# A change to a kernel

A Trainium2 kernel in raw Bass. Each change is traced through the code before it is run; then its result is given, and at the end why.

## The inputs

From the reference program:

~~~python
kernel_name = 'mk_decoder_postln_d2_seqx_r8_d598a5'
~~~

The reference program's inputs, by name, type and shape:

~~~text
x: float32 [32, 128, 128]
ctx_1024: float32 [32, 128, 128]
L0_attn_Wq: float32 [128, 128]
L0_attn_bq: float32 [128]
L0_attn_Wk: float32 [128, 128]
L0_attn_bk: float32 [128]
L0_attn_Wv: float32 [128, 128]
L0_attn_bv: float32 [128]
L0_attn_Wo: float32 [128, 128]
L0_attn_bo: float32 [128]
L0_attn_dist_scale: float32 []
L0_attn_W1: float32 [128, 512]
L0_attn_b1: float32 [512]
L0_attn_W2: float32 [512, 128]
L0_attn_b2: float32 [128]
L0_attn_ln1_g: float32 [128]
L0_attn_ln1_b: float32 [128]
L0_attn_ln2_g: float32 [128]
L0_attn_ln2_b: float32 [128]
L0_xattn_Wq: float32 [128, 128]
L0_xattn_bq: float32 [128]
L0_xattn_Wk: float32 [128, 128]
L0_xattn_bk: float32 [128]
L0_xattn_Wv: float32 [128, 128]
L0_xattn_bv: float32 [128]
L0_xattn_Wo: float32 [128, 128]
L0_xattn_bo: float32 [128]
L0_ffn_Wg: float32 [8, 128]
L0_ffn_W1: float32 [8, 256, 128]
L0_ffn_b1: float32 [8, 256]
L0_ffn_W2: float32 [8, 256, 128]
L0_ffn_b2: float32 [8, 256]
L0_ffn_W3: float32 [8, 128, 256]
L0_ffn_b3: float32 [8, 128]
L1_attn_w_qkv: float32 [128, 384]
L1_attn_w_proj: float32 [128, 128]
L1_attn_b_proj: float32 [128]
L1_xattn_Wi: float32 [128, 128]
L1_xattn_bi: float32 [128]
L1_xattn_Wg: float32 [128, 128]
L1_xattn_bg: float32 [128]
L1_xattn_A: float32 [128, 128]
L1_xattn_Bm: float32 [128, 128]
L1_xattn_Wo: float32 [128, 128]
L1_xattn_bo: float32 [128]
L1_xattn_decay: float32 [1, 16, 1]
L1_ffn_switch_w: float32 [128, 8]
L1_ffn_switch_b: float32 [8]
L1_ffn_w1: float32 [8, 128, 512]
L1_ffn_b1: float32 [8, 512]
L1_ffn_w2: float32 [8, 512, 128]
L1_ffn_b2: float32 [8, 128]
~~~

## The kernel

This version passes the check below. Parts that the changes do not touch are left out, as marked.

~~~python
from contextlib import ExitStack
import numpy as np
import concourse.bass as bass
from concourse import mybir
F32 = mybir.dt.float32
BF16 = mybir.dt.bfloat16
I32 = mybir.dt.int32
U32 = mybir.dt.uint32
ACT = mybir.ActivationFunctionType
ALU = mybir.AluOpType
AX = mybir.AxisListType
P = 128
BATCH = 32
SLOTS = 4
TURNS = BATCH // SLOTS
# ... lines 16 to 23 left out
EXPERTS = 8
# ... lines 25 to 27 left out
REGION = TOKENS + P
# ... lines 29 to 35 left out
        self.eng, self.sem, self.turn, self.per_turn, self.count = eng, sem, turn, per_turn, 0
    def mark(self, ins):
        ins.then_inc(self.sem, 1)
        self.count += 1
        return self.sem, self.turn * self.per_turn + self.count
# ... lines 41 to 44 left out
LEAD = 8
def give_leads(eng, ctx):
    for sem in ctx.led:
# ... lines 48 to 53 left out
    def sem(self, name, lead=0):
        self.sems.append(self.nc.alloc_semaphore(name))
        if lead:
            self.led.append(self.sems[-1])
        return self.sems[-1]
# ... lines 59 to 61 left out
def stand_alone(eng, c):
    eng.sem_inc(c["stood"], 1)
# ... lines 64 to 67 left out
def repeat(ap, n):
    return ap.unsqueeze(1).to_broadcast([ap.shape[0], n, ap.shape[1]])
# ... lines 70 to 78 left out
ROWS = tuple((n, P) for n in ("a_bv", "a_bo", "a_b2", "ln1_g", "ln1_b", "ln2_g", "ln2_b", "x_bv", "x_bo", "l_bo")) + (
    ("iota8", EXPERTS), ("row_base", EXPERTS), ("gate1_b", EXPERTS), ("iota_tiles", TILES0), ("ds_col", 1))
PARTS = 4
def load_constants(nc, ctx, d):
    c = dict()
    loads = []
    def sb(name, shape, dt=F32):
        return ctx.enter_context(nc.sbuf_tensor("c_" + name, shape, dt))
    def packed(name, members):
        tile, at = sb(name, [P, sum(n for _, n in members)]), 0
# ... lines 89 to 96 left out
    rows, n = packed("rows", ROWS)
# ... lines 98 to 147 left out
def norm_buffers(nc, ctx, tag, c):
    def sb(name, shape):
        return ctx.enter_context(nc.sbuf_tensor(f"{tag}_{name}", shape, F32))
# ... lines 151 to 153 left out
def dve_norm_begin(nc, dve, n, chain, src, src_step, gain=None):
    steps = list(src_step)
    for s in range(SLOTS):
        chain.wait(steps[s])
        steps[s] = chain.mark(nc.vector.bn_stats(n["stats"][s][:], src[s]))
# ... lines 159 to 161 left out
        steps[s] = chain.mark(nc.vector.bn_aggr(n["mv"][:, s, :], n["stats"][s][:]))
# ... lines 163 to 169 left out
def dve_norm_end(nc, dve, n, chain, index, src, steps, dst, offset=None, free=None, done=None):
    steps = list(steps)
    dve.wait_ge(n["rstd_ready"], index + 1)
    for s in range(SLOTS):
        if free:
            free(s)
        if offset:
            chain.wait(steps[s])
# ... lines 178 to 182 left out
        if done is None:
            steps[s] = chain.mark(ins)
        else:
            ins.then_inc(done[0], 1)
            steps[s] = done[0], done[2] + done[1] * SLOTS + (s + 1)
    return steps
def dve_norm(nc, dve, n, chain, index, src, src_step, dst, affine=None, free=None, done=None):
    gain, offset = affine or (None, None)
    steps = dve_norm_begin(nc, dve, n, chain, src, src_step, gain)
    return dve_norm_end(nc, dve, n, chain, index, src, steps, dst, offset, free, done)
def pool_norm(nc, pool, n, c, index):
    pool.wait_ge(n["var_ready"], index + 1)
    nc.gpsimd.tensor_tensor(n["rstd"][:], n["ve"][:], c["minus_half"][:], ALU.pow).then_inc(n["rstd_ready"], 1)
def banks(nc, ctx, tag):
    def by_slot(name):
        return [ctx.enter_context(nc.psum_tensor(f"{tag}_bank_{name}{s}", [P, 512], F32)) for s in range(SLOTS)]
    return dict(x=by_slot("x"), y=by_slot("y"))
LOGITS, COUNTS = 2, 3
def route_buffers(nc, ctx, tag, picks):
    def sb(name, shape, dt=F32):
        return ctx.enter_context(nc.sbuf_tensor(f"{tag}_{name}", shape, dt))
    def sem(name, lead=0):
        return ctx.sem(f"{tag}_{name}", lead)
    return dict(picks=picks, logits=sb("logits", [P, SLOTS, EXPERTS]), top=sb("top", [P, SLOTS, 8]),
                at=sb("at", [P, SLOTS, 8], U32), at_f=sb("at_f", [P, SLOTS, 8]),
# ... lines 208 to 218 stand in the diff
                                start=True, stop=True)
    last.then_inc(r["logits_done"], 1)
def pe_count(nc, pe, r, c, bank, turn):
    pe.wait_ge(r["hot_ready"], turn + 1)
    for s in range(SLOTS + 1):
        out = bank[COUNTS][:, s * EXPERTS:(s + 1) * EXPERTS]
        for before in range(s):
            last = nc.tensor.matmul(out, lhsT=c["ones"][:], rhs=r["any"][:, before, :], start=before == 0,
                                    stop=s == SLOTS and before == s - 1)
        if s < SLOTS:
            nc.tensor.matmul(out, lhsT=c["tri"][:], rhs=r["any"][:, s, :], start=s == 0, stop=True)
    last.then_inc(r["counted"], 1)
def dve_route(nc, dve, r, c, chain, turn, bank, gate_bias, kept):
    picks, taken = r["picks"], kept["taken"]
    wide = [P, SLOTS, EXPERTS]
    def of_turn(big, q):
        return big[:, bass.ds(turn * SLOTS, SLOTS), q:q + 1].rearrange("p n o -> p (n o)")
    dve.wait_ge(r["logits_done"], turn + 1)
    logits = bank[LOGITS][:, 0:SLOTS * EXPERTS].rearrange("p (s e) -> p s e", e=EXPERTS)
    if gate_bias is None:
        step = chain.mark(nc.vector.tensor_copy(r["logits"][:], logits))
    else:
        step = chain.mark(nc.vector.tensor_tensor(r["logits"][:], logits, repeat(gate_bias[:], SLOTS), ALU.add))
    chain.wait(step)
    stand_alone(dve, c)
    steps = [chain.mark(nc.vector.max(r["top"][:, s, :], r["logits"][:, s, :])) for s in range(SLOTS)]
    for s in range(SLOTS):
        chain.wait(steps[s])
        stand_alone(dve, c)
        step = chain.mark(nc.vector.max_index(r["at"][:, s, :], r["top"][:, s, :], r["logits"][:, s, :]))
    nc.vector.tensor_tensor(r["gap"][:], (r["logits"] if picks == 1 else r["top"])[:],
                            r["top"][:, :, 0:1].to_broadcast(wide), ALU.subtract).then_inc(r["gap_ready"], 1)
# ... lines 251 to 253 left out
        step = chain.mark(nc.vector.tensor_tensor(r["hot"][q][:], repeat(c["iota8"][:], SLOTS),
                                                  r["at_f"][:, :, q:q + 1].to_broadcast(wide), ALU.is_equal))
    chain.wait(step)
    if picks == 2:
        nc.vector.tensor_tensor(r["any"][:], r["hot"][0][:], r["hot"][1][:], ALU.add).then_inc(r["hot_ready"], 1)
# ... lines 259 to 262 left out
        step = chain.mark(nc.vector.reduce_sum(r["den"][:], r["ex"][:], AX.X))
    else:
        step = chain.mark(nc.vector.tensor_scalar_add(r["den"][:], r["ex"][:, :, 1], 1.0))
# ... lines 266 to 268 left out
    nc.vector.tensor_copy(of_turn(kept["weights"], 0), r["den"][:])
    if picks == 2:
        nc.vector.tensor_tensor(of_turn(kept["weights"], 1), r["den"][:], r["ex"][:, :, 1], ALU.mult)
    dve.wait_ge(r["counted"], turn + 1)
    counts = bank[COUNTS][:, 0:(SLOTS + 1) * EXPERTS].rearrange("p (s e) -> p s e", e=EXPERTS)
    step = chain.mark(nc.vector.tensor_tensor(r["place"][:], counts[:, 0:SLOTS, :], repeat(taken[:], SLOTS), ALU.add))
    chain.wait(step)
    after = chain.mark(nc.vector.tensor_tensor(taken[:], counts[:, SLOTS, :], taken[:], ALU.add))
    steps = [chain.mark(nc.vector.tensor_tensor(r["put"][q][:], r["hot"][q][:], r["place"][:], ALU.mult))
# ... lines 278 to 280 left out
        step = chain.mark(nc.vector.reduce_sum(of_turn(kept["rows"], q), r["put"][q][:], AX.X))
# ... lines 282 to 284 left out
    nc.vector.tensor_copy(r["row_u"][:], kept["rows"][:, bass.ds(turn * SLOTS, SLOTS), :]).then_inc(r["rows_ready"], 1)
    chain.wait(after)
def act_route(nc, act, r, turn):
    act.wait_ge(r["gap_ready"], turn + 1)
    nc.scalar.activation(r["ex"][:], r["gap"][:], ACT.Exp).then_inc(r["ex_ready"], 1)
# ... lines 290 to 296 left out
def pool_scattered(pool, r, turn):
    for s in range(SLOTS):
        pool.wait_ge(r["scattered"][s], (turn + 1) * (16 * r["picks"]))
        pool.sem_inc(r["rows_free"], 1)
def table_buffers(nc, ctx, kept, tag):
    def sb(name, shape, dt=F32):
        return ctx.enter_context(nc.sbuf_tensor(f"{tag}_{name}", shape, dt))
# ... lines 304 to 315 left out
def write_pads(eng, pad, t, sorted_rows, half):
    eng.wait_ge(t["free_ready"], 1)
    rows = load_registers(eng, t["name"], t["free"][0:1, half * SLOTS:(half + 1) * SLOTS], EXPERTS * REGION - P)
# ... lines 319 to 322 left out
def dve_table(nc, dve, c, kept, t, returned=True):
# ... lines 324 to 335 left out
    step(nc.vector.tensor_tensor(need_f[:], kept["taken"][:], c["row_base"][:], ALU.subtract))
# ... lines 337 to 348 left out
    step(nc.vector.tensor_tensor(weighed[:], past[:], repeat(need[:], tiles), ALU.mult))
    step(nc.vector.reduce_sum(first[:], weighed[:], AX.X))
    step(nc.vector.tensor_tensor(tile[:], tile[:], first[:], ALU.subtract))
    step(nc.vector.tensor_scalar_mul(row[:], expert[:], float(REGION)))
    step(nc.vector.scalar_tensor_tensor(out=row[:], in0=tile[:], scalar=float(P), in1=row[:],
                                        op0=ALU.mult, op1=ALU.add))
# ... lines 355 to 361 left out
    step(nc.vector.scalar_tensor_tensor(out=shift[:], in0=shift[:], scalar=float(P), in1=c["row_base"][:],
                                        op0=ALU.mult, op1=ALU.subtract))
    nc.vector.tensor_copy(jump[:, 0:1], shift[:, 0:1])
    step(nc.vector.tensor_tensor(jump[:, 1:EXPERTS], shift[:, 1:EXPERTS], shift[:, 0:EXPERTS - 1], ALU.subtract))
    rows = kept["rows"][:, 0:BATCH, :].rearrange("p n k -> p (n k)")
    step(nc.vector.tensor_tensor(over[:], bcast(rows, EXPERTS), repeat(c["row_base"][:], n_rows), ALU.is_ge))
    step(nc.vector.tensor_tensor(over[:], over[:], repeat(jump[:], n_rows), ALU.mult))
    step(nc.vector.reduce_sum(moved[:], over[:], AX.X))
    step(nc.vector.tensor_tensor(out_f[:], moved[:], rows, ALU.add))
    nc.vector.memset(kept["weights"][:, BATCH:, :], 0.0)
    nc.vector.memset(kept["out_rows"][:, BATCH:, :], 0)
    step(nc.vector.tensor_copy(kept["out_rows"][:, 0:BATCH, :].rearrange("p n k -> p (n k)"), out_f[:]))
def ring(nc, ctx, name, shape, n, dt=F32):
    return [ctx.enter_context(nc.sbuf_tensor(f"{name}_{k}", shape, dt)) for k in range(n)]
SHIFT = 4
FRAME = 2 * G
# ... lines 378 to 386 stand in the diff
    return (place // G, n, place % G) if 0 <= n < BATCH else None
ENCODE_TICKS = range(-11, FRAME * (BATCH + SHIFT) + 64)
UNIT_NUMBER = {tick: k for k, tick in enumerate(t for t in ENCODE_TICKS if unit_at(t))}
# ... lines 390 to 397 left out
LATE = 4
VEC_TURNS = turns([("bias", 0)] + [use for tick in ENCODE_TICKS for use in (
    ("back0", at(tick, 6)), ("qk_wo1", frame_at(tick, -8, 48)), ("wo0_w2", frame_at(tick, 10, 18)), ("back1", at(tick, 43)),
    ("logits", group_at(tick, 61)), ("counts", group_at(tick, 69))) if use[1] is not None])
ACT_TURNS = turns([("bias", 0)] + [use for tick in ENCODE_TICKS for use in (
    ("mix0_v0", frame_at(tick, 8, -8)), ("x2_x3", at(tick, 27, BATCH + LATE)), ("q1v1", at(tick, 28)),
    ("x_x1_mix1", frame_at(tick, -11, 13, 45)), ("hidden", at(tick, 14))) if use[1] is not None])
def phase_encode(nc, c, d, scr, keep, experts0):
    with Phase(nc) as ctx:
        def sem(name, lead=0):
            return ctx.sem("e_" + name, lead)
        def tiles(name, shape, n=2):
            return ring(nc, ctx, "e_" + name, shape, n)
        def bank(name):
            return ctx.enter_context(nc.psum_tensor(f"e_bank_{name}", [P, 512], F32))
# ... lines 413 to 415 left out
        kept = keep["route0"]
# ... lines 417 to 427 left out
        x2, x3, xT23 = tiles("x2", [P, P]), tiles("x3", [P, P], 10), tiles("x2T_x3T", [P, 2, P], 7)
# ... lines 429 to 434 left out
        vec_written, vec_read, act_written, act_read = sem("vec_written"), sem("vec_read"), sem("act_written"), sem("act_read")
# ... lines 436 to 447 left out
        def _(sp):
            give_leads(sp, ctx)
            def load(n):
                if n >= 4:
                    sp.wait_ge(act_written, ACT_TURNS["x_x1_mix1", n - 6] + 1)
# ... lines 453 to 457 left out
            sp.wait_ge(act_written, ACT_TURNS["x_x1_mix1", -2] + 1)
            load_experts(sp, keep, experts0, d, ("m_wgv", "m_wd", "m_bgv", "m_bd"))
            for tick in ENCODE_TICKS:
                if (n := at(tick, -8)) is not None:
                    sp.wait_ge(act_read, ACT_TURNS["x_x1_mix1", n - 2] + 1)
                    sp.dma_start(dram_tile(scr["ctxT"], n), xc[n % 6][:, P:2 * P]).then_inc(ctx_saved[n % 6], 16)
                    if n + 4 < BATCH:
                        load(n + 4)
                if (n := at(tick, 56)) is not None:
                    sp.wait_ge(x3_ready, n + 1)
                    sp.dma_start(dram_tile(scr["x3"], n), x3[n % 10][:]).then_inc(x3_saved[n % 10], 16)
            write_pads(sp, c["zeros"], table, scr["sorted0"], 0)
# ... lines 470 to 475 left out
        def _(pool):
            def power(kind, n):
                slot = 2 * kind + n % 2
                pool.wait_ge(var_ready[kind], n + 1)
                nc.gpsimd.tensor_tensor(rstd[slot][:], ve[slot][:], c["minus_half"][:, 0:1], ALU.pow).then_inc(rstd_ready[kind], 1)
# ... lines 481 to 486 stand in the diff
                if (n := at(tick, 20)) is not None:
                    power(1, n)
                if (n := at(tick, 51)) is not None:
# ... lines 490 to 492 left out
                if (n := at(tick, -8)) is not None:
                    pool.wait_ge(x_loaded[n % 4], (n // 4) * 32 + 32)
                    if n == 0:
                        pool.wait_ge(vec_read, 1)
                    if n >= 4:
                        pool.wait_ge(vec_read, VEC_TURNS["wo0_w2", n - 3] + 1)
# ... lines 499 to 502 left out
                if (n := at(tick, -6)) is not None:
                    pool.wait_ge(vec_read, VEC_TURNS["qk_wo1", n - 1] + 1)
# ... lines 505 to 507 left out
                if (n := at(tick, 26)) is not None:
                    pool.wait_ge(x2_ready, n + 1)
                    if n >= 4:
                        pool.wait_ge(vec_read, VEC_TURNS["qk_wo1", n + 2] + 1)
                    nc.gpsimd.tensor_tensor(x2_bo[n % 4][:], x2[n % 2][:], bo[:, 1, :], ALU.add).then_inc(x2_bo_ready, 1)
                if (n := at(tick, 13)) is not None:
                    pool.wait_ge(x1_ready, n + 1)
                    if n >= 3:
                        pool.wait_ge(vec_read, VEC_TURNS["wo0_w2", n - 1] + 1)
                    nc.gpsimd.tensor_tensor(x1_b2[n % 3][:], x1[n % 2][:], c["a_b2"][:], ALU.add).then_inc(x1_b2_ready, 1)
                if (n := at(tick, 29)) is not None:
                    if n >= 2:
# ... lines 520 to 536 stand in the diff
                pe.wait_ge(probs_ready, k + 1)
                if k:
                    pe.wait_ge(probs_t_ready, k)
                for j in range(G):
                    last = nc.tensor.transpose(turned_bank[:, j * P:(j + 1) * P], pr[k % 3][:, j, :], c["ident"][:])
                last.then_inc(probs_turned, 1)
            def weigh(att, n, g, k):
                pe.wait_ge(probs_t_ready, k + 1)
                if g == 0:
                    pe.wait_ge(act_read, (ACT_TURNS["q1v1", n] if att else ACT_TURNS["mix0_v0", n - 1]) + 1)
# ... lines 547 to 557 left out
            def window(k, g):
                bank_free(k - G + g)
                nc.tensor.matmul(quad[:, g, :], lhsT=c["ident_bf"][:], rhs=repeat(c["window_bf"][:], G), start=True, stop=False)
# ... lines 561 to 564 left out
            def scores(att, n, k):
                if att:
                    pe.wait_ge(k1_ready, n + 1)
                    pe.wait_ge(act_read, ACT_TURNS["q1v1", n] + 1)
# ... lines 569 to 571 left out
                for g in range(G):
                    rows = slice(32 * g, 32 * g + 32)
# ... lines 574 to 583 left out
            for tick in ENCODE_TICKS:
                place = tick % FRAME
# ... lines 586 to 640 left out
                if (n := at(tick, 6)) is not None:
                    pe.wait_ge(mix_copied, UNIT_NUMBER[8 * n] // G + 1)
                    pe.wait_ge(vec_read, VEC_TURNS["back0", n])
# ... lines 644 to 649 left out
                if (n := at(tick, 43)) is not None:
                    pe.wait_ge(mix_copied, UNIT_NUMBER[8 * n + 36] // G + 1)
                    pe.wait_ge(vec_read, VEC_TURNS["back1", n])
# ... lines 653 to 655 left out
                if (n := at(tick, 28)) is not None:
                    pe.wait_ge(act_read, ACT_TURNS["q1v1", n])
                    nc.tensor.matmul(act_bank[:, 0:P], lhsT=c["x_wq"][:], rhs=xT23[n % 7][:, 0, :], start=True, stop=True)
                    nc.tensor.matmul(act_bank[:, P:2 * P], lhsT=xc[n % 6][:, P:2 * P], rhs=c["x_wv"][:], start=True, stop=True)\
                        .then_inc(act_written, 1)
                if (f := frame_at(tick, -11, 13, 45)) is not None:
                    pe.wait_ge(act_read, ACT_TURNS["x_x1_mix1", f])
# ... lines 663 to 669 left out
                    if (n := at(tick, 45)) is not None:
                        pe.wait_ge(vec_read, VEC_TURNS["back1", n] + 1)
                        last = nc.tensor.transpose(act_bank[:, 3 * P:4 * P], mix[1][:], c["ident"][:])
                    last.then_inc(act_written, 1)
                if (n := at(tick, 14)) is not None:
                    pe.wait_ge(act_read, ACT_TURNS["hidden", n])
                    for k in range(FF1 // P):
# ... lines 677 to 698 stand in the diff
        def _(act):
            def read(name, n):
                act.wait_ge(act_written, ACT_TURNS[name, n] + 1)
            read("bias", 0)
            nc.scalar.activation(bvT[:].rearrange("p a t -> p (a t)"), act_bank[:, 0:2 * P], ACT.Copy).then_inc(act_read, 1)
            act.wait_ge(buffers_set, 2)
            for tick in ENCODE_TICKS:
# ... lines 706 to 721 left out
                if (f := frame_at(tick, 9, -7)) is not None:
                    read("mix0_v0", f)
# ... lines 724 to 728 left out
                    last.then_inc(act_read, 1)
                if (n := at(tick, 27, BATCH + LATE)) is not None:
                    read("x2_x3", n)
                    both = slice(0 if n < BATCH else 1, 2 if n >= LATE else 1)
                    nc.scalar.activation(xT23[n % 7][:, both, :], act_bank[:, 0:2 * P].rearrange("p (a t) -> p a t", t=P)[:, both, :],
                                         ACT.Copy).then_inc(act_read, 1)
                if (n := at(tick, 29)) is not None:
                    read("q1v1", n)
                    nc.scalar.activation(q1[n % 2][:], act_bank[:, 0:P], ACT.Identity, bias=c["x_bq"][:])
                    nc.scalar.activation(va[1][n % 3][:, :, 0:DH], act_bank[:, P:2 * P].rearrange("p (h d) -> p h d", d=DH), ACT.Copy)\
                        .then_inc(act_read, 1)
                if (f := frame_at(tick, -10, 14, 46)) is not None:
                    read("x_x1_mix1", f)
# ... lines 742 to 749 left out
                    last.then_inc(act_read, 1)
                if (n := at(tick, 15)) is not None:
                    read("hidden", n)
                    for k in range(FF1 // P):
                        last = nc.scalar.activation(hid[n % 2][:, k * P:(k + 1) * P], act_bank[:, k * P:(k + 1) * P], ACT.Relu,
                                                    bias=c["a_b1"][:, k:k + 1])
                    last.then_inc(act_read, 1)
                if unit_at(tick - 1):
# ... lines 758 to 765 stand in the diff
        @block.vector
        def _(dve):
            for k in range(3):
# ... lines 769 to 774 stand in the diff
            dve.wait_ge(buffers_set, 1)
            for k in range(3):
                nc.vector.memset(va[0][k][:, :, DH:DH + 1], 1.0)
# ... lines 778 to 781 left out
            def read(name, n):
                dve.wait_ge(vec_written, VEC_TURNS[name, n] + 1)
# ... lines 784 to 796 left out
            def sums(att, n):
                read(f"back{att}", n)
                nc.vector.reciprocal(rs[att][:], vec_bank[:].rearrange("p (h c) -> p h c", c=VC)[:, :, DH]).then_inc(rsum_ready[att], 1)
            def scaled(att, n):
                dve.wait_ge(rsum_ready[att], n + 1)
                if n:
                    dve.wait_ge(act_read, (ACT_TURNS["x_x1_mix1", n + 4] if att else ACT_TURNS["mix0_v0", n]) + 1)
                nc.vector.tensor_tensor(mix[att][:].rearrange("p (h d) -> p h d", d=DH),
# ... lines 805 to 823 stand in the diff
                nc.vector.tensor_tensor(r["gap"][:], r["top"][:], r["top"][:, :, 0:1].to_broadcast(wide), ALU.subtract)\
                    .then_inc(r["gap_ready"], 1)
                chain.wait(step)
                chain.wait(chain.mark(nc.vector.tensor_copy(r["at_f"][:], r["at"][:])))
                for q in range(2):
                    step = chain.mark(nc.vector.tensor_tensor(r["hot"][q][:], repeat(c["iota8"][:], SLOTS),
# ... lines 830 to 862 stand in the diff
            for tick in ENCODE_TICKS:
                if unit_at(tick):
                    (att, n, g), k = unit_at(tick), UNIT_NUMBER[tick]
# ... lines 866 to 869 left out
                    if att or light(tick):
                        nc.vector.tensor_reduce(nmax[k % 4][:], bank, AX.X, ALU.max, negate=True).then_inc(max_ready, 1)
# ... lines 872 to 880 left out
                if (f := frame_at(tick, 11, 19)) is not None:
                    read("wo0_w2", f)
# ... lines 883 to 888 left out
                    last.then_inc(vec_read, 1)
# ... lines 890 to 948 left out
                if (n := at(tick, 55)) is not None:
                    dve.wait_ge(rstd_ready[3], n + 1)
                    if n >= 10:
                        dve.wait_ge(x3_saved[n % 10], n // 10 * 16)
                        dve.wait_ge(r["rows_free"], LEAD + n - 9)
                    nc.vector.tensor_scalar(x3[n % 10][:], sub4[n % 2][:], mv[6 + n % 2][:, 0:1], rstd[6 + n % 2][:],
# ... lines 955 to 962 left out
                    scaled(0, n)
                if (n := at(tick, 23)) is not None:
                    chain.wait(shaped)
# ... lines 966 to 980 stand in the diff
        return ctx.enter_context(nc.sbuf_tensor(name + tag, shape, F32))
    resident = dict(streamed=ring(nc, ctx, "streamed" + tag, [P, FF1 + BLOCKS1], UPS)) if not up else dict(up=sb("up", [P, EXPERTS, FF1]), up_b=sb("up_b", [P, EXPERTS, FF1]))
    return dict(down=sb("down", [P, EXPERTS, down, P]), down_b=sb("down_b", [P, EXPERTS, P]), **resident)
# ... lines 984 to 989 left out
AHEAD = 8
LAG = 2
def phase_experts(nc, c, keep, kept, e, tag, gated, sorted_rows, out_rows, loaded):
    with Phase(nc) as ctx:
        def sb(name, shape, n=SLOTS):
            return ring(nc, ctx, f"{tag}_{name}", shape, n)
        def sem(name):
            return ctx.sem(f"{tag}_{name}")
# ... lines 998 to 1002 left out
        rows, rowsT, pre, h, hT, y = (sb("rows", [P, P], AHEAD), sb("rowsT", [P, P]), sb("pre", [P, FF1]), sb("h", [P, hidden]),
# ... lines 1004 to 1123 left out
def gather_buffers(nc, ctx, tag, picks, sets=1):
    def sb(name, shape, dt=F32):
        return [ctx.enter_context(nc.sbuf_tensor(f"{tag}_{name}{h}", shape, dt)) for h in range(sets)]
    return dict(picks=picks, rows=sb("g_rows", [P, SLOTS, picks], U32), weights=sb("g_weights", [P, SLOTS, picks]),
                y=[[[ctx.enter_context(nc.sbuf_tensor(f"{tag}_g_y{h}_{q}_{s}", [P, P], F32)) for s in range(SLOTS)]
                    for q in range(picks)] for h in range(sets)],
                rows_ready=ctx.sem(f"{tag}_g_rows_ready"),
                gathered=[[ctx.sem(f"{tag}_g_gathered{h}_{s}") for s in range(SLOTS)] for h in range(sets)])
def pool_gather(nc, pool, g, c, kept, turn, src, h=0):
    nc.gpsimd.tensor_copy(g["weights"][h][:], kept["weights"][:, bass.ds(turn * SLOTS, SLOTS), :])
    nc.gpsimd.tensor_copy(g["rows"][h][:], kept["out_rows"][:, bass.ds(turn * SLOTS, SLOTS), :]).then_inc(g["rows_ready"], 1)
    pool.wait_ge(g["rows_ready"], turn + 1)
    stand_alone(pool, c)
    for s in range(SLOTS):
        for q in range(g["picks"]):
            nc.gpsimd.indirect_dma_start(out=g["y"][h][q][s][:], out_offset=None, in_=src,
                                         in_offset=bass.IndirectOffsetOnAxis(ap=g["rows"][h][:, s, q:q + 1], axis=0))\
                .then_inc(g["gathered"][h][s], 16)
def due(tick, offset):
    n, rest = divmod(tick - offset, G)
    return n if rest == 0 and 0 <= n < BATCH else None
# ... lines 1145 to 1150 left out
RING = 12
# ... lines 1152 to 1155 left out
def span_at(tick, offset, first=None, second=None):
# ... lines 1157 to 1164 left out
def recur_buffers(nc, ctx):
    def sb(name, shape):
        return ctx.enter_context(nc.sbuf_tensor("r_" + name, shape, F32))
    return dict(tokens=ctx.enter_context(nc.sbuf_tensor("r_tokens", [P, BATCH], U32)),
                hot=ctx.enter_context(nc.sbuf_tensor("r_hot", [P, SLOTS + 2, EXPERTS], BF16)),
                fade=sb("fade", [P, SPAN // 2]), minus_wa=sb("minus_wa", [P, P]), first_row=sb("first_row", [P, P]),
                below=sb("below", [P, EXPERTS]), pad=sb("pad", [P, ROW1]), first_squares=sb("first_squares", [P, 2, SPAN]),
                mem=[sb(f"mem{k}", [P, SPAN]) for k in range(2)], ctxT=sb("ctxT", [P, BATCH, P]), loaded=nc.alloc_semaphore("recur_loaded"),
# ... lines 1173 to 1184 left out
def phase_decode(nc, c, d, keep, scr, xT_all, experts1, recur):
    with Phase(nc) as ctx:
        def sem(name):
            return ctx.sem("d_" + name)
        def tiles(name, shape, n=2):
            return ring(nc, ctx, "d_" + name, shape, n)
        def bank(name):
            return ctx.enter_context(nc.psum_tensor(f"d_bank_{name}", [P, 512], F32))
# ... lines 1193 to 1196 left out
        x3, sub4, x4, x4T, x4_bo = (tiles("x3", [P, P], 4), tiles("sub4", [P, P]), tiles("x4", [P, P]), tiles("x4T", [P, P]),
# ... lines 1198 to 1225 left out
        def _(sp):
            def load(b):
                if b >= 4:
                    sp.wait_ge(joined4, b - 3)
                sp.dma_start(x3[b % 4][:], dram_tile(scr["x3"], b)).then_inc(x3_loaded[b % 4], 16)
# ... lines 1231 to 1239 left out
        def _(pool):
            def gather(b):
                if b >= 4:
                    pool.wait_ge(joined4, b - 3)
                for q in range(2):
                    nc.gpsimd.indirect_dma_start(out=y[q][b % 4][:], out_offset=None, in_=scr["expert_out0"],
                                                 in_offset=bass.IndirectOffsetOnAxis(ap=route["out_rows"][:, b, q:q + 1], axis=0))\
                        .then_inc(gathered[b % 4], 16)
            for tick in TICKS:
                if (b := due(tick, -6)) is not None:
# ... lines 1250 to 1255 left out
                    nc.gpsimd.tensor_tensor(k_place[b % 2][:], repeat(qk[b % 2][:, 1, :], G), bcast(c["mask_q"][:], P), ALU.mult)\
                        .then_inc(k_ready, 1)
                if (b := due(tick, 11)) is not None:
# ... lines 1259 to 1261 left out
                if (b := due(tick, -13)) is not None:
# ... lines 1263 to 1265 left out
                    nc.gpsimd.tensor_tensor(x4_bo[b % 7][:], x4[b % 2][:], c["l_bo"][:], ALU.add).then_inc(x4_bo_ready, 1)
                if (b := due(tick, -17)) is not None:
                    pool.wait_ge(var4_ready, b + 1)
                    nc.gpsimd.tensor_tensor(rstd[b % 4][:], ve[b % 4][:], c["minus_half"][:, 0:1], ALU.pow)\
# ... lines 1270 to 1276 stand in the diff
            pool.wait_ge(recur["loaded"], RECUR_LOADS)
            for k in range(2):
                part = recur["ctxT"][:, :, k * STEPS:(k + 1) * STEPS]
# ... lines 1280 to 1282 left out
        def _(pe):
            def mask(b, g):
                nc.tensor.matmul(quad[:, g, :], lhsT=c["ident_bf"][:], rhs=repeat(c["causal_bf"][:], G), start=True, stop=False)
            def scores(b):
                pe.wait_ge(k_ready, b + 1)
                for g in range(G):
                    rows = slice(32 * g, 32 * g + 32)
                    last = nc.tensor.matmul(quad[:, g, :], lhsT=qk[b % 2][rows, 0, :],
                                            rhs=k_place[b % 2][rows, :, :].rearrange("p j u -> p (j u)"), start=False, stop=True)
# ... lines 1292 to 1529 left out
def phase_recurrent(nc, c, d, scr, keep, e, xT_all, experts1):
    with Phase(nc) as ctx:
        def sb(name, shape, dt=F32):
            return ctx.enter_context(nc.sbuf_tensor("n_" + name, shape, dt))
        def sem(name):
            return ctx.sem("n_" + name)
# ... lines 1536 to 1539 left out
        kept = keep["route1"]
        states = sb("states", [P, P, BATCH])
        later_squares = sb("squares", [P, SPANS - 2, SPAN])
        fade, minus_wa, first_row, below, pad, tokens, hot, mem = (
# ... lines 1544 to 1552 left out
        raw, logits, gap = sb("raw", [P, SLOTS, EXPERTS]), sb("logits", [P, SLOTS, EXPERTS]), sb("gap", [P, SLOTS, EXPERTS])
        ex, total = sb("ex", [P, SLOTS, EXPERTS]), sb("total", [P, SLOTS])
        top, cand, pick = sb("top", [P, SLOTS]), sb("cand", [P, SLOTS, EXPERTS]), sb("pick", [P, SLOTS])
        counts, place, put = sb("counts", [P, SLOTS + 1, EXPERTS]), sb("place", [P, SLOTS, EXPERTS]), sb("put", [P, SLOTS, EXPERTS])
        row_u = [sb(f"row_u{k}", [P, SLOTS], U32) for k in range(2)]
# ... lines 1558 to 1565 left out
        logits_done, logits_kept, hot_ready, counted, counts_kept, rows_ready = (
            sem(n) for n in ("logits_done", "logits_kept", "hot_ready", "counted", "counts_kept", "rows_ready"))
        gaps_ready, ex_ready, tokens_ready, spare_padded, tabled = (
            sem(n) for n in ("gaps_ready", "ex_ready", "tokens_ready", "spare_padded", "tabled"))
        scattered = [sem(f"scattered{k}") for k in range(RING)]
# ... lines 1571 to 1596 left out
        def _(pool):
            chain = Chain(pool, pool_links, 0, 0)
            def scatter(n):
                i, s = divmod(n, SLOTS)
                if s == 0:
                    pool.wait_ge(rows_ready, i + 1)
                    pool.wait_ge(tokens_ready, i + 1)
                nc.gpsimd.indirect_dma_start(out=scr["sorted1"], in_=x6_rows[:, n % RING, :], in_offset=None,
                                             out_offset=bass.IndirectOffsetOnAxis(ap=row_u[i % 2][:, s:s + 1], axis=0))\
                    .then_inc(scattered[n % RING], 16)
# ... lines 1607 to 1750 left out
        def _(dve):
            chain = Chain(dve, links, 0, 0)
            for tick in TICKS_RECUR:
# ... lines 1754 to 1817 left out
                if (i := quad_at(tick, 37)) is not None:
                    dve.wait_ge(counts_kept, i + 1)
                    placed = chain.mark(nc.vector.tensor_tensor(place[:], counts[:, 0:SLOTS, :], repeat(kept["taken"][:], SLOTS),
                                                                ALU.add))
                    chain.wait(placed)
                    taken = chain.mark(nc.vector.tensor_tensor(kept["taken"][:], counts[:, SLOTS, :], kept["taken"][:], ALU.add))
                    put_step = chain.mark(nc.vector.tensor_tensor(put[:], hot[:, 1:SLOTS + 1, :], place[:], ALU.mult))
                if (i := quad_at(tick, 38)) is not None:
                    rows = kept["rows"][:, i * SLOTS:(i + 1) * SLOTS, 0]
# ... lines 1827 to 1839 left out
def phase_last(nc, c, d, keep, kept, e, sorted_rows, out, loaded):
    with Phase(nc) as ctx:
        def sb(name, shape, n):
            return ring(nc, ctx, f"f_{name}", shape, n)
        def sem(name):
            return ctx.sem(f"f_{name}")
# ... lines 1846 to 1848 left out
        rows, up, up_loaded = sb("rows", [P, ROW1], ROWS_RING), e["streamed"], keep["up_loaded"]
        rowsT, hT, y, sub, x7 = sb("rowsT", [P, P], 4), sb("hT", [P, FF1], 4), sb("y", [P, P], 2), sb("sub", [P, P], 4), sb("x7", [P, P], X7_RING)
        stats, ve, mv, rstd = sb("stats", [P, 6], 2), sb("var_eps", [P, 2], 2), sb("mean_var", [P, 2, 2], 2), sb("rstd", [P, 2], 2)
        rows_loaded, scattered = ([sem(f"{name}{s}") for s in range(n)] for name, n in (
            ("rows_loaded", ROWS_RING), ("scattered", X7_RING)))
# ... lines 1854 to 2032 left out
    rows = np.concatenate([out[k] for k, _ in ROWS])
# ... lines 2034 to 2038 left out
    def sb(name, shape, dt=F32):
        return ctx.enter_context(nc.sbuf_tensor("keep_" + name, shape, dt))
    def routing(tag, picks, tiles):
        return dict(picks=picks, tiles=tiles, weights=sb("weights" + tag, [P, BATCH + SLOTS, picks]),
                     rows=sb("rows" + tag, [P, BATCH + SLOTS, picks]), taken=sb("taken" + tag, [P, EXPERTS]),
                     out_rows=sb("out_rows" + tag, [P, BATCH + SLOTS, picks], U32),
                     tile_expert=sb("tile_expert" + tag, [P, tiles], I32),
                     tile_row=sb("tile_row" + tag, [P, tiles], I32))
# ... lines 2047 to 2051 left out
        keep, scr = keep_buffers(nc, ctx), scratch(nc)
# ... lines 2053 to 2081 left out
~~~

## The check

Each version is built for the chip and then run in the instruction-level simulator with its race detector on. The run must end, and the outputs must be finite and agree with the reference within bounds. A version can fail by a data race, a semaphore race, a deadlock, NaN or inf, wrong values, a read of memory that it has not written, or a refusal by the build. The simulator fills memory that was never written with NaN and refuses most reads of bytes that still belong to an earlier tile.

## Change 1, to the kernel above

~~~diff
--- before.py
+++ after.py
@@ -208,11 +208,11 @@
                 hot=[sb(f"hot{q}", [P, SLOTS, EXPERTS]) for q in range(picks)],
                 any=sb("any", [P, SLOTS, EXPERTS], BF16), place=sb("place", [P, SLOTS, EXPERTS]),
                 put=[sb(f"put{q}", [P, SLOTS, EXPERTS]) for q in range(picks)],
-                row_u=sb("row_u", [P, SLOTS, picks], U32), gap=sb("gap", [P, SLOTS, EXPERTS]),
+                row_u=[sb(f"row_u{k}", [P, SLOTS, picks], U32) for k in range(2)], gap=sb("gap", [P, SLOTS, EXPERTS]),
                 ex=sb("ex", [P, SLOTS, EXPERTS]), den=sb("den", [P, SLOTS]),
                 logits_done=sem("logits_done"), gap_ready=sem("gap_ready"), ex_ready=sem("ex_ready"),
                 hot_ready=sem("hot_ready"), counted=sem("counted"), rows_ready=sem("rows_ready", LEAD),
-                scattered=[sem(f"scattered{s}") for s in range(SLOTS)], rows_free=sem("rows_free", LEAD))
+                scattered=[sem(f"scattered{s}") for s in range(SLOTS + 1)], rows_free=sem("rows_free", LEAD))
 def pe_logits(nc, pe, r, bank, xT, gate):
     for s in range(SLOTS):
         last = nc.tensor.matmul(bank[LOGITS][:, s * EXPERTS:(s + 1) * EXPERTS], lhsT=xT[s], rhs=gate[:],
@@ -378,9 +378,15 @@
 def at(tick, offset, count=BATCH):
     n, rest = divmod(tick - offset, FRAME)
     return n if rest == 0 and 0 <= n < count else None
+GROUP_FIRST = [0] + list(range(SLOTS - 1, BATCH, SLOTS))
+GROUP_SIZE = [b - a for a, b in zip(GROUP_FIRST, GROUP_FIRST[1:] + [BATCH])]
+GROUPS = len(GROUP_SIZE)
 def group_at(tick, offset):
     n = at(tick, offset)
-    return n if n is not None and n % SLOTS == SLOTS - 1 else None
+    ends = [GROUP_FIRST[i] + GROUP_SIZE[i] - 1 for i in range(GROUPS)]
+    return ends.index(n) if n in ends else None
+def groups_with(s, i):
+    return sum(size > s for size in GROUP_SIZE[:i + 1])
 def unit_at(tick):
     frame, place = divmod(tick, FRAME)
     n = frame - SHIFT * (place // G)
@@ -481,6 +487,14 @@
             def by_place(att, n):
                 nc.gpsimd.tensor_tensor(k_place[att][n % 2][:], repeat(qkk[n % 6][:, 1 + att, :], G), bcast(c["mask_q"][:], P), ALU.mult)\
                     .then_inc((k0_ready, k1_ready)[att], 1)
+            def scatter(i, s):
+                if s == 0:
+                    pool.wait_ge(r["rows_ready"], LEAD + i + 1)
+                    stand_alone(pool, c)
+                for q in range(2):
+                    nc.gpsimd.indirect_dma_start(
+                        out=scr["sorted0"], out_offset=bass.IndirectOffsetOnAxis(ap=r["row_u"][i % 2][:, s, q:q + 1], axis=0),
+                        in_=x3[(GROUP_FIRST[i] + s) % 10][:], in_offset=None).then_inc(r["scattered"][s if i < GROUPS - 1 else SLOTS], 16)
             for tick in ENCODE_TICKS:
                 if (n := at(tick, 12)) is not None:
                     power(0, n)
@@ -520,17 +534,21 @@
                         pool.wait_ge(scores_done, UNIT_NUMBER[8 * n + 20] // G + 1)
                     by_place(1, n)
                 for s in range(SLOTS):
-                    if (n := group_at(tick, (74, 78, 82, 86)[s])) is not None:
-                        if s == 0:
-                            pool.wait_ge(r["rows_ready"], LEAD + n // SLOTS + 1)
-                            stand_alone(pool, c)
-                        for q in range(2):
-                            nc.gpsimd.indirect_dma_start(
-                                out=scr["sorted0"], out_offset=bass.IndirectOffsetOnAxis(ap=r["row_u"][:, s, q:q + 1], axis=0),
-                                in_=x3[(n - 3 + s) % 10][:], in_offset=None).then_inc(r["scattered"][s], 16)
-                if (n := group_at(tick, 94)) is not None:
-                    pool_scattered(pool, r, n // SLOTS)
-                    pool.drain()
+                    i = group_at(tick, 74 + 4 * s)
+                    if i is not None and i < GROUPS - 2 and s < GROUP_SIZE[i]:
+                        scatter(i, s)
+                if (i := group_at(tick, 74)) is not None and i >= GROUPS - 2:
+                    for s in range(GROUP_SIZE[i]):
+                        scatter(i, s)
+                if (i := group_at(tick, 94)) is not None:
+                    if i == GROUPS - 1:
+                        pool.wait_ge(r["scattered"][SLOTS], 32)
+                    else:
+                        for s in range(GROUP_SIZE[i]):
+                            pool.wait_ge(r["scattered"][s], groups_with(s, i) * 32)
+                            pool.sem_inc(r["rows_free"], 1)
+                    if i < GROUPS - 2:
+                        pool.drain()
         @block.tensor
         def _(pe):
             def turn(k):
@@ -677,22 +695,23 @@
                         last = nc.tensor.matmul(act_bank[:, k * P:(k + 1) * P], lhsT=c["a_w1"][:, k * P:(k + 1) * P],
                                                 rhs=x1T[n % 2][:], start=True, stop=True)
                     last.then_inc(act_written, 1)
-                if (n := group_at(tick, 61)) is not None:
-                    pe.wait_ge(act_read, ACT_TURNS["x2_x3", n + LATE] + 1)
-                    pe.wait_ge(vec_read, VEC_TURNS["logits", n])
-                    for s in range(SLOTS):
+                if (i := group_at(tick, 61)) is not None:
+                    pe.wait_ge(act_read, ACT_TURNS["x2_x3", GROUP_FIRST[i] + GROUP_SIZE[i] - 1 + LATE] + 1)
+                    pe.wait_ge(vec_read, VEC_TURNS["logits", i])
+                    for s in range(GROUP_SIZE[i]):
                         last = nc.tensor.matmul(vec_bank[:, s * EXPERTS:(s + 1) * EXPERTS],
-                                                lhsT=xT23[(n - 3 + LATE + s) % 7][:, 1, :], rhs=c["gate0"][:], start=True, stop=True)
+                                                lhsT=xT23[(GROUP_FIRST[i] + LATE + s) % 7][:, 1, :], rhs=c["gate0"][:], start=True, stop=True)
                     last.then_inc(vec_written, 1)
-                if (n := group_at(tick, 69)) is not None:
-                    pe.wait_ge(r["hot_ready"], n // SLOTS + 1)
-                    pe.wait_ge(vec_read, VEC_TURNS["counts", n])
-                    for s in range(SLOTS + 1):
+                if (i := group_at(tick, 69)) is not None:
+                    pe.wait_ge(r["hot_ready"], i + 1)
+                    pe.wait_ge(vec_read, VEC_TURNS["counts", i])
+                    size = GROUP_SIZE[i]
+                    for s in range(size + 1):
                         out = vec_bank[:, s * EXPERTS:(s + 1) * EXPERTS]
                         for before in range(s):
                             last = nc.tensor.matmul(out, lhsT=c["ones"][:], rhs=r["any"][:, before, :], start=before == 0,
-                                                    stop=s == SLOTS and before == s - 1)
-                        if s < SLOTS:
+                                                    stop=s == size and before == s - 1)
+                        if s < size:
                             nc.tensor.matmul(out, lhsT=c["tri"][:], rhs=r["any"][:, s, :], start=s == 0, stop=True)
                     last.then_inc(vec_written, 1)
         @block.scalar
@@ -758,8 +777,8 @@
                     k = UNIT_NUMBER[tick - 1]
                     act.wait_ge(probs_turned, k + 1)
                     nc.scalar.activation(pt[k % 2][:], turned_bank[:], ACT.Copy).then_inc(probs_t_ready, 1)
-                if (n := group_at(tick, 67)) is not None:
-                    act_route(nc, act, r, n // SLOTS)
+                if (i := group_at(tick, 67)) is not None:
+                    act_route(nc, act, r, i)
             write_pads(act, c["zeros"], table, scr["sorted0"], 1)
             load_function(nc, c, ACT.Silu)
             pads_written(act, table, 1)
@@ -769,6 +788,8 @@
                 nc.vector.memset(va[0][k][:], 0.0)
                 last = nc.vector.memset(va[1][k][:], 0.0)
             last.then_inc(buffers_set, 1)
+            for k in ("top", "at"):
+                nc.vector.memset(r[k][:], 0)
             nc.vector.tensor_copy(kept["taken"][:], c["row_base"][:])
             for k, name in enumerate(("a_bq", "a_bk", "x_bk")):
                 nc.vector.tensor_copy(bias3[:, k:k + 1], c[name][:])
@@ -805,19 +826,19 @@
                                         vec_bank[:].rearrange("p (h c) -> p h c", c=VC)[:, :, 0:DH],
                                         bcast(rs[att][:], DH), ALU.mult).then_inc(vec_read, 1)
             def of_turn(big, i, q):
-                return big[:, i * SLOTS:(i + 1) * SLOTS, q:q + 1].rearrange("p n o -> p (n o)")
-            def copied(n):
-                read("logits", n)
-                if n // SLOTS:
-                    dve.wait_ge(r["ex_ready"], n // SLOTS)
+                return big[:, GROUP_FIRST[i]:GROUP_FIRST[i] + GROUP_SIZE[i], q:q + 1].rearrange("p n o -> p (n o)")
+            def copied(i):
+                read("logits", i)
+                if i:
+                    dve.wait_ge(r["ex_ready"], i)
                 nc.vector.tensor_copy(r["logits"][:], vec_bank[:, 0:SLOTS * EXPERTS].rearrange("p (s e) -> p s e", e=EXPERTS))\
                     .then_inc(vec_read, 1)
-            def picked(n):
+            def picked(i):
                 wide = [P, SLOTS, EXPERTS]
-                dve.wait_ge(vec_read, VEC_TURNS["logits", n] + 1)
+                dve.wait_ge(vec_read, VEC_TURNS["logits", i] + 1)
                 stand_alone(dve, c)
-                steps = [chain.mark(nc.vector.max(r["top"][:, s, :], r["logits"][:, s, :])) for s in range(SLOTS)]
-                for s in range(SLOTS):
+                steps = [chain.mark(nc.vector.max(r["top"][:, s, :], r["logits"][:, s, :])) for s in range(GROUP_SIZE[i])]
+                for s in range(GROUP_SIZE[i]):
                     chain.wait(steps[s])
                     stand_alone(dve, c)
                     step = chain.mark(nc.vector.max_index(r["at"][:, s, :], r["top"][:, s, :], r["logits"][:, s, :]))
@@ -830,33 +851,34 @@
                                                               r["at_f"][:, :, q:q + 1].to_broadcast(wide), ALU.is_equal))
                 chain.wait(step)
                 nc.vector.tensor_tensor(r["any"][:], r["hot"][0][:], r["hot"][1][:], ALU.add).then_inc(r["hot_ready"], 1)
-            def counted(n):
-                i, taken = n // SLOTS, kept["taken"]
-                read("counts", n)
+            def counted(i):
+                taken, size = kept["taken"], GROUP_SIZE[i]
+                read("counts", i)
                 counts = vec_bank[:, 0:(SLOTS + 1) * EXPERTS].rearrange("p (s e) -> p s e", e=EXPERTS)
-                place = chain.mark(nc.vector.tensor_tensor(r["place"][:], counts[:, 0:SLOTS, :], repeat(taken[:], SLOTS), ALU.add))
+                place = chain.mark(nc.vector.tensor_tensor(r["place"][:, 0:size, :], counts[:, 0:size, :], repeat(taken[:], size), ALU.add))
                 dve.wait_ge(r["ex_ready"], i + 1)
                 den = chain.mark(nc.vector.tensor_scalar_add(r["den"][:], r["ex"][:, :, 1], 1.0))
                 chain.wait(place)
-                nc.vector.tensor_tensor(taken[:], counts[:, SLOTS, :], taken[:], ALU.add).then_inc(vec_read, 1)
+                nc.vector.tensor_tensor(taken[:], counts[:, size, :], taken[:], ALU.add).then_inc(vec_read, 1)
                 return place, den
-            def placed(n, place, den):
-                i = n // SLOTS
+            def placed(i, place, den):
+                size = GROUP_SIZE[i]
                 chain.wait(den)
                 den = chain.mark(nc.vector.reciprocal(r["den"][:], r["den"][:]))
                 chain.wait(place)
-                steps = [chain.mark(nc.vector.tensor_tensor(r["put"][q][:], r["hot"][q][:], r["place"][:], ALU.mult)) for q in range(2)]
+                steps = [chain.mark(nc.vector.tensor_tensor(r["put"][q][:, 0:size, :], r["hot"][q][:, 0:size, :], r["place"][:, 0:size, :], ALU.mult)) for q in range(2)]
                 chain.wait(den)
                 stand_alone(dve, c)
-                nc.vector.tensor_copy(of_turn(kept["weights"], i, 0), r["den"][:])
-                nc.vector.tensor_tensor(of_turn(kept["weights"], i, 1), r["den"][:], r["ex"][:, :, 1], ALU.mult)
+                nc.vector.tensor_copy(of_turn(kept["weights"], i, 0), r["den"][:, 0:size])
+                nc.vector.tensor_tensor(of_turn(kept["weights"], i, 1), r["den"][:, 0:size], r["ex"][:, 0:size, 1], ALU.mult)
                 for q in range(2):
                     chain.wait(steps[q])
-                    step = chain.mark(nc.vector.reduce_sum(of_turn(kept["rows"], i, q), r["put"][q][:], AX.X))
+                    step = chain.mark(nc.vector.reduce_sum(of_turn(kept["rows"], i, q), r["put"][q][:, 0:size, :], AX.X))
                 chain.wait(step)
-                dve.wait_ge(r["rows_free"], LEAD + i * SLOTS)
+                if i >= 2:
+                    dve.wait_ge(r["rows_free"], LEAD + GROUP_FIRST[i - 1])
                 stand_alone(dve, c)
-                nc.vector.tensor_copy(r["row_u"][:], kept["rows"][:, i * SLOTS:(i + 1) * SLOTS, :]).then_inc(r["rows_ready"], 1)
+                nc.vector.tensor_copy(r["row_u"][i % 2][:, 0:size, :], kept["rows"][:, GROUP_FIRST[i]:GROUP_FIRST[i] + size, :]).then_inc(r["rows_ready"], 1)
             read("bias", 0)
             nc.vector.tensor_tensor(bo[:, 0, :], vec_bank[:, 0:P], c["a_bo"][:], ALU.add)
             nc.vector.tensor_tensor(bo[:, 1, :], vec_bank[:, P:2 * P], c["x_bo"][:], ALU.add).then_inc(vec_read, 1)
@@ -966,15 +988,15 @@
                     spread2 = spread(2, n, sub3[n % 2][:])
                     mean2 = mean(2, n, spread2)
                     variance(2, n, mean2)
-                if (n := group_at(tick, 62)) is not None:
-                    copied(n)
-                if (n := group_at(tick, 63)) is not None:
-                    picked(n)
-                if (n := group_at(tick, 70)) is not None:
-                    place_step, den_step = counted(n)
-                if (n := group_at(tick, 71)) is not None:
-                    placed(n, place_step, den_step)
-            dve.wait_ge(r["rows_ready"], LEAD + TURNS)
+                if (i := group_at(tick, 62)) is not None:
+                    copied(i)
+                if (i := group_at(tick, 70)) is not None:
+                    place_step, den_step = counted(i)
+                if (i := group_at(tick, 71)) is not None:
+                    placed(i, place_step, den_step)
+                if (i := group_at(tick, 63)) is not None:
+                    picked(i)
+            dve.wait_ge(r["rows_ready"], LEAD + GROUPS)
             dve_table(nc, dve, c, keep["route0"], table)
 def expert_buffers(nc, ctx, tag, down, up=True):
     def sb(name, shape):
@@ -1270,7 +1292,9 @@
                         .then_inc(rstd4_ready, 1)
                 if (b := due(tick, -26)) is not None and b in (12, 22):
                     pool.drain()
-                if (b := due(tick, -25)) is not None:
+                if tick == -5:
+                    gather(4)
+                if (b := due(tick, -25)) is not None and b != 4:
                     gather(b)
                 if tick == 104:
                     pool.drain()
~~~

### Trace

1. Hunks in order.
 - `route_buffers`: `row_u` becomes two [P,4,picks] U32 buffers. `scattered` grows to five semaphores.
 - Tables: `GROUP_FIRST`, `GROUP_SIZE` and `GROUPS` are added. `group_at` returns a group index; `groups_with` counts groups.
 - Pool: `scatter(i, s)` is added, the last two groups issue in one tick, waits count per slot, and the last two drains go.
 - PE: logits and counts use the group size. ACT: `act_route` takes `i`.
 - DVE: memsets of `top` and `at`; `copied`, `picked`, `counted`, `placed` by group; `picked` moves after `placed`; the `rows_free` wait only for `i >= 2`; the final wait is `LEAD + GROUPS`.
 - Decode: gather 4 moves to tick -5.

2. Tables. `list(range(3, 32, 4))` gives 3,7,...,31, so GROUP_FIRST = 0,3,7,11,15,19,23,27,31. Sizes are 3, seven times 4, then 1. GROUPS is 9, and the ends are 2,6,...,30,31. FRAME is 8, as `UNIT_NUMBER[8 * n]` shows. Only groups 7 and 8 end one frame apart. The last tick used is 94+248=342, and ENCODE_TICKS ends below 8*36+64=352.

3. PE and bank turns. In the VEC_TURNS list, logits stand before counts within a tick. At tick 309, `group_at(309,61)` is 8 and `group_at(309,69)` is 7, so the turns run logits 8, then counts 7. PE code emits logits first, in agreement. On DVE at tick 310, `copied(8)` comes first and then `counted(7)`, in agreement again.
 Does PE block DVE here? PE stops at counts 7 until `copied(8)` increments `vec_read`. The last unit tick is 8*35+7=287 and x3 of tile 31 is at 303, so the visible tile-offset work is over. There is no cycle.

4. Logits operands. Group 8 reads `xT23[(31+4)%7]`, slot 0, and waits for `x2_x3` of 35, which `at(tick, 27, BATCH + LATE)` supplies at 307. Group 1 reads entries 7..10, slots 0..3, at tick 109; entry 14, the next in slot 0, comes at 139. Group 0 reads slots 4,5,6. All are the intended tiles.

5. Counts. For size 1: s=0 runs `tri` with start; s=1 runs `ones` over `any[:,0]` with start=True and `stop=s == size and before == s - 1` true, and sets `last`. For size 3, s=3 sums befores 0..2. The chains are sequential, so a start that clears the bank's bits does not cut an open chain, by the PSUM rule in the Trainium skill. DVE takes `counts[:, 0:size, :]` and `counts[:, size, :]`, all written.

6. Short groups: unwritten reads? `copied` reads 32 columns of `vec_bank`, while group 0 wrote 24 and group 8 writes 8. Columns 24:32 hold an older turn; the bias turn, read as `vec_bank[:, P:2 * P]` and `[:, 0:P]`, filled 0:256 first. The Trainium skill says start clears bits and leaves bytes readable. The data are finite, and `max` runs only for `range(GROUP_SIZE[i])`.
 The gap then reads all of `top`, and `at_f` copies all of `at`. Slot 3 in group 0 was never produced by `max`; `nc.vector.memset(r[k][:], 0)` fills both. Is that memset ordered with the reads? It precedes on the same in-order queue, and `picked` waits on `vec_read`, incremented by the much later DVE copy. Thus ex[:,3] is exp(0)=1, and hot and `any` of slot 3 are finite and unused. In group 8 the unused slots hold group 7's values.

7. Buffers shared by groups 7 and 8. At tick 311 `placed(7)` precedes `picked(8)` after the reorder. `hot` is overwritten only after `chain.wait(steps[q])`. `any` is overwritten after `counted(7)` waited for the counts matmuls.
 `ex`: `act_route(8)` waits for gap_ready 9, posted by `picked(8)` behind the reads of `ex` in `placed(7)`. `gap`: `copied(8)` has waited for `ex_ready` 8, so ACT has finished reading gap 7. With the old order, `picked(8)` would have overwritten `hot` early; the new order closes that.
 `taken`: the update in `counted(7)` carries the `vec_read` increment, and PE's counts 8 waits on it before `counted(8)` can read.

8. Kept tables. Slices 0:3, 3:7, ..., 27:31, 31:32 cover 32 tiles once. For size 1, `of_turn` gives [P,1], the reduce input is [P,1,8], and `den[:, 0:1]` matches.

9. Row buffer reuse. `placed(2)` waits for LEAD+3, the three tiles of group 0, before rewriting `row_u[0]`. A middle trip: `placed(5)` waits for LEAD+15, groups 0..3. Last: `placed(8)` waits for LEAD+27, groups 0..6; Pool frees group 6 at 94+208=302, ahead of 319. Pool reads only `s < size`, written by `0:size`.
 Ring x3: tile n waits for LEAD+n-9, so tile n-10 is freed; its group ends at n-7 at the latest, Pool tick 38+8n, before DVE's 55+8n. Group 8 posts no `rows_free`; the largest demand is 22 for x3 and 27 for row_u, and 31 are posted.

10. Semaphores. Group 7 waits for `groups_with(0,7)*32`=256 and `groups_with(3,7)*32`=224, matching increments of 32 per tile, since group 0 has no slot 3. Is one semaphore shared by two groups in flight? Group 6 is awaited at 302 and group 7 issues at 314. Group 8 issues at 322 while group 7 may fly, but uses `scattered[SLOTS]`. The wait for 32 there has two DMAs and needs both.
 `rows_ready`: DVE may post group 8 before Pool waits for LEAD+8. The posts come from one engine in order, so the wait still implies the eighth. The first two `rows_free` waits are removed; Pool's posts still follow its own `rows_ready` wait, and LEAD+1 cannot be reached by Pool's few posts alone. The body of `give_leads` is left out.

11. Missing drains. Groups 7 and 8 issue 8+2 indirect DMAs, and Pool waits for their full counts at 334 and 342, so their data land. Whether a drain also frees descriptor space is not shown; the Trainium skill gives the carveout, but no rule tied to a drain. The phase exit is left out.

12. Decode. Gather 4 moves from tick -9 to -5, ahead of gather 5. It waits for `joined4` 1, and Pool before it waits only for var4 of tile 3. Tile 4's var wait is at -1. No cycle appears.

13. Other users. `dve_route` and `pool_scattered` still use the old shapes of `r`. `r["row_u"][:]` would be a list there, but no printed phase calls it; the encode and recurrent phases have their own code.

14. Weighing. No fault was found. The riskiest access is `picked(8)` rewriting `hot` and `gap` beside group 7; the order `placed(i, place_step, den_step)` before `picked(i)` together with `dve.wait_ge(r["ex_ready"], i)` closes it. The dropped drains and the unseen lead lines are what remains open. The forecast is a pass.

Verdict before the run: it passes the check (chance of passing: 81 in 100).

### Result

The version passed the check.

## Why change 1 passed

A near version failed with a semaphore race:

~~~text
SemaphoreRace: Pool (I-1436) waits for semaphore $114 e_scattered0 >= 256, which can be met by Pool (I-1405) (incremented it to 240), Pool (I-1408) (incremented it to 256) and also by Pool (I-1431) (incremented it to 272), Pool (I-1434) (incremented it to 288): on hardware the wait may pass after either.
~~~

From that version to this one:

~~~diff
--- before.py
+++ after.py
@@ -213,5 +213,5 @@
                 logits_done=sem("logits_done"), gap_ready=sem("gap_ready"), ex_ready=sem("ex_ready"),
                 hot_ready=sem("hot_ready"), counted=sem("counted"), rows_ready=sem("rows_ready", LEAD),
-                scattered=[sem(f"scattered{s}") for s in range(SLOTS)], rows_free=sem("rows_free", LEAD))
+                scattered=[sem(f"scattered{s}") for s in range(SLOTS + 1)], rows_free=sem("rows_free", LEAD))
 def pe_logits(nc, pe, r, bank, xT, gate):
     for s in range(SLOTS):
@@ -495,5 +495,5 @@
                     nc.gpsimd.indirect_dma_start(
                         out=scr["sorted0"], out_offset=bass.IndirectOffsetOnAxis(ap=r["row_u"][i % 2][:, s, q:q + 1], axis=0),
-                        in_=x3[(GROUP_FIRST[i] + s) % 10][:], in_offset=None).then_inc(r["scattered"][s], 16)
+                        in_=x3[(GROUP_FIRST[i] + s) % 10][:], in_offset=None).then_inc(r["scattered"][s if i < GROUPS - 1 else SLOTS], 16)
             for tick in ENCODE_TICKS:
                 if (n := at(tick, 12)) is not None:
@@ -542,7 +542,10 @@
                         scatter(i, s)
                 if (i := group_at(tick, 94)) is not None:
-                    for s in range(GROUP_SIZE[i]):
-                        pool.wait_ge(r["scattered"][s], groups_with(s, i) * 32)
-                        pool.sem_inc(r["rows_free"], 1)
+                    if i == GROUPS - 1:
+                        pool.wait_ge(r["scattered"][SLOTS], 32)
+                    else:
+                        for s in range(GROUP_SIZE[i]):
+                            pool.wait_ge(r["scattered"][s], groups_with(s, i) * 32)
+                            pool.sem_inc(r["rows_free"], 1)
                     if i < GROUPS - 2:
                         pool.drain()
@@ -1290,5 +1293,7 @@
                 if (b := due(tick, -26)) is not None and b in (12, 22):
                     pool.drain()
-                if (b := due(tick, -21)) is not None:
+                if tick == -5:
+                    gather(4)
+                if (b := due(tick, -25)) is not None and b != 4:
                     gather(b)
                 if tick == 104:
~~~

The tail is where this could most easily have broken. Group 7 issues its scatters at tick 314 and group 8 at 322, but Pool waits for group 7 only at 334, so both groups can be in flight. `GROUP_SIZE` is 4 for group 7 and 1 for group 8, and both have a slot 0.

In the near version both used `r["scattered"][s]`. The wait of `groups_with(0, 7) * 32` = 256 is the message's `e_scattered0 >= 256`. Group 7's two slot-0 DMAs bring the count to 240 and 256, group 8's two to 272 and 288. Early completions of group 8 could therefore fill the count while group 7's rows were still moving.

`r["scattered"][s if i < GROUPS - 1 else SLOTS]` sends group 8 to a fifth semaphore, created by `range(SLOTS + 1)`. Pool then waits for 32 there, which takes both of group 8's DMAs.

The deciding rule is that two DMAs in flight must not share a semaphore when a wait counts one and not the other, unless the uncounted increments are ordered after that wait or after the counted ones; otherwise one's completions can satisfy the other's wait. The message states it for this pair, and the Trainium skill's DMA page agrees (one semaphore per in-flight slot). Earlier groups are safe on shared slots: group 6 is awaited at 302, before 314.

The trace in hindsight. Step 10 decided it: it set 302 against 314, then named group 8 at 322 "while group 7 may fly", with `scattered[SLOTS]` as the closing line.

Step 12 has a false step: "Pool before it waits only for var4 of tile 3". Earlier ticks hold the `var4_ready` waits of tiles 0 to 2, and at tick -5 `due(tick, -13)` also gives b = 2, with the lines ahead of its add left out.

Step 10's lead argument rests on left-out lines. The pass settles, for the simulator only, the two dropped drains, the moved gather and the lead waits. On a chip they are not run.

To carry over. When a regrouping puts two batches of scatter DMAs closer together, check whether the later batch is issued before the wait on the earlier one; if so, and if that wait does not count the later batch and nothing orders the later increments after the counted ones, the two need separate completion semaphores.
